# A change to a kernel

A Trainium2 kernel in raw Bass. Each change is traced through the code before it is run; then its result is given, and at the end why.

## The inputs

The reference program's inputs, by name, type and shape:

~~~text
x: float32 [128, 512]
src: int32 [2176]
dst: int32 [2176]
L0_gnn_W: float32 [8, 512, 64]
L0_gnn_a: float32 [8, 128, 1]
L0_ffn_r_w1: float32 [512, 128]
L0_ffn_r_b1: float32 [128]
L0_ffn_r_w2: float32 [128, 3]
L0_ffn_r_b2: float32 [3]
L0_ffn_wq0: float32 [512, 512]
L0_ffn_wk0: float32 [512, 512]
L0_ffn_wv0: float32 [512, 512]
L0_ffn_wo0: float32 [512, 512]
L0_ffn_wq1: float32 [512, 512]
L0_ffn_wk1: float32 [512, 256]
L0_ffn_wv1: float32 [512, 256]
L0_ffn_wo1: float32 [512, 512]
L0_ffn_wq2: float32 [512, 512]
L0_ffn_wk2: float32 [512, 64]
L0_ffn_wv2: float32 [512, 64]
L0_ffn_wo2: float32 [512, 512]
L1_gnn_norm1_g: float32 [512]
L1_gnn_norm1_b: float32 [512]
L1_gnn_norm2_g: float32 [512]
L1_gnn_norm2_b: float32 [512]
L1_gnn_W_conv: float32 [512, 512]
L1_gnn_b_conv: float32 [512]
L1_gnn_Wq: float32 [512, 512]
L1_gnn_Wk: float32 [512, 512]
L1_gnn_Wv: float32 [512, 512]
L1_gnn_Wo: float32 [512, 512]
L1_gnn_proj: float32 [256, 64]
L1_ffn_w_q: float32 [512, 512]
L1_ffn_keys: float32 [8, 256, 2, 32]
L1_ffn_weight_down_embed: float32 [2048, 512]
L1_ffn_weight_up_embed: float32 [2048, 512]
L2_gnn_virt_h: float32 [1, 512]
L2_gnn_virt_edge_index: int32 [2, 1]
L2_gnn_Wq: float32 [512, 512]
L2_gnn_Wk: float32 [512, 512]
L2_gnn_Wv: float32 [512, 512]
L2_gnn_bn_gamma: float32 [512]
L2_gnn_bn_beta: float32 [512]
L2_ffn_gate_Wk: float32 [512, 512]
L2_ffn_gate_bk: float32 [512]
L2_ffn_expert_queries: float32 [8, 512]
L2_ffn_Wqkv: float32 [8, 1536, 512]
L2_ffn_bqkv: float32 [8, 1536]
L2_ffn_Wo: float32 [8, 512, 512]
L2_ffn_bo: float32 [8, 512]
L2_ffn_g1: float32 [8, 512]
L2_ffn_be1: float32 [8, 512]
L2_ffn_W1: float32 [8, 64, 512]
L2_ffn_bf1: float32 [8, 64]
L2_ffn_W2: float32 [8, 512, 64]
L2_ffn_bf2: float32 [8, 512]
L2_ffn_g2: float32 [8, 512]
L2_ffn_be2: float32 [8, 512]
L3_gnn_W1: float32 [512, 512]
L3_gnn_b1: float32 [512]
L3_gnn_W2: float32 [512, 512]
L3_gnn_b2: float32 [512]
L3_gnn_W3: float32 [512, 512]
L3_gnn_b3: float32 [512]
L3_ffn_router_w: float32 [512, 8]
L3_ffn_router_b: float32 [8]
L3_ffn_Wi: float32 [8, 512, 2048]
L3_ffn_Wh: float32 [8, 512, 2048]
L3_ffn_b: float32 [8, 2048]
L3_ffn_Wo: float32 [8, 512, 512]
L3_ffn_bo: float32 [8, 512]
~~~

## The kernel

This version passes the check below. Parts that the changes do not touch are left out, as marked.

~~~python
from contextlib import ExitStack
import concourse.bass as bass
from concourse import mybir
F32 = mybir.dt.float32
BF16 = mybir.dt.bfloat16
I32 = mybir.dt.int32
U32 = mybir.dt.uint32
ALU = mybir.AluOpType
ACT = mybir.ActivationFunctionType
AX = mybir.AxisListType
P = 128
D = 512
CH = D // P
H = 8
DH = D // H
EDGES_PER_PARTITION = 2176 // P
EPS = 1e-5
# ... lines 18 to 24 left out
PICKS = TOPK * TOPK
# ... lines 26 to 30 left out
N1G, N1B, N2G, N2B, BCONV, BNG, BNB, GATEB, GCNB1, GCNB2 = range(10)
DENSE_USED = {
# ... lines 33 to 39 stand in the diff
}
DENSE = list(DENSE_USED)
SLOTS = 6
STEPS = {
# ... lines 44 to 52 left out
                           ("route_selected", 1), ("gcn_deg_ready", 1), ("adjacency_ready", 2), ("mean_sd_ready", 1),
                           ("gcn_sd_ready", 1)],
# ... lines 55 to 61 stand in the diff
                         ("perf_kv_ready", 2), ("perf_q_t_ready0", 1), ("perf_ctx_ready", 1), ("perf_ctx_t_ready0", 1)],
# ... lines 63 to 69 stand in the diff
    "exph_scalar_steps": [("exph_q_ready", 1), ("exph_exp_ready", 2), ("exph_v_ready", 1), ("gate_keys_ready", 1),
                          ("gate_exp_ready", 1), ("router_exp_ready", 1)],
# ... lines 72 to 81 left out
def build(nc, A, out):
    ctx = ExitStack()
    signals = {}
    def sig(name):
        name = STEP_BASE.get(name, (name, 0))[0]
        if name not in signals:
            signals[name] = ctx.enter_context(nc.semaphore(name))
        return signals[name]
    def at(name, value):
        return sig(name), STEP_BASE.get(name, (name, 0))[1] + value
    with ctx:
        def sb(name, shape, dt=F32):
            return ctx.enter_context(nc.sbuf_tensor(name, shape, dt))
        ps = ctx.enter_context(nc.psum_tensor("ps", [P, 8, 512], F32))
# ... lines 96 to 112 left out
        gcn_b3 = sb("gcn_b3", [P, D])
# ... lines 114 to 118 left out
        ident = sb("ident", [P, P])
# ... lines 120 to 140 left out
        z_t = sb("z_t", [P, CH, P])
        acc = sb("acc", [P, D])
        qk_t = sb("qk_t", [P, 2 * CH, P])
        v = sb("v", [P, H * (DH + 1)])
        prob_store = sb("prob_store", [P, 4 * 4 * (DH + 1)])
        prob = prob_store[:, 0:H * P].rearrange("p (h n) -> p h n", h=H)
        prob_t = sb("prob_t", [P, H, P])
        ctxv = sb("ctxv", [P, D])
        ctx_t = sb("ctx_t", [P, CH, P])
# ... lines 150 to 152 left out
        h1_t = sb("h1_t", [F2 + 1, P])
        h2 = sb("h2", [P, D])
# ... lines 155 to 160 stand in the diff
        bn_st = sb("bn_st", [P, CH, 6])
        bn_mv = sb("bn_mv", [P, CH, 2])
# ... lines 163 to 166 left out
        nmax = sb("nmax", [P, H])
        nmax_s = sb("nmax_s", [P, H])
        rsum = sb("rsum", [P, H])
        rinv = sb("rinv", [P, H])
        s_cat = sb("s_cat", [P, 40])
        gat_l = sb("gat_l", [40, P])
        gat_r = sb("gat_r", [40, H, P])
# ... lines 174 to 186 left out
        picksum = sb("picksum", [P, H])
        pickinv = sb("pickinv", [P, H])
# ... lines 189 to 206 left out
        for n, name in enumerate(DENSE):
            so_far[n % SLOTS] += 32 if name == "peer_tables" else 16
# ... lines 209 to 213 left out
        peer_down = slot("peer_tables")[:, 0:CH * PICKS].rearrange("p (c n) -> p c n", c=CH)
        peer_up = slot("peer_tables")[:, CH * PICKS:CH * PICKS + 2 * D].rearrange("p (c n) -> p c n", c=2)
        heads_v = v[:, :].rearrange("p (h e) -> p h e", h=H)
# ... lines 217 to 226 left out
        def bank(b):
            return ps[:, b, :]
        def bank_heads(b):
            return ps[:, b, :].rearrange("p (h d) -> p h d", h=H)
        def ctx_half(copy, a):
            r = slice(DH * a, DH * a + DH)
# ... lines 233 to 239 left out
        def _(sp):
            def load_dense(name):
# ... lines 242 to 246 left out
                if name == "peer_tables":
                    sp.dma_start(peer_down, A["peer_down"][:, :, 0:PICKS]).then_inc(s, 16)
                    sp.dma_start(peer_up, A["peer_up"][0:PICKS, :].rearrange("(c p) n -> p c n", p=P)).then_inc(s, 16)
# ... lines 250 to 279 left out
            sp.dma_start(gcn_b3[:], A["gcn_b3"].broadcast_to([P, D])).then_inc(sig("late_params_landed"), 16)
# ... lines 281 to 288 left out
            first = CH * P
            sp.dma_start(ew[:, 0, 0:first], A["gqa_wq"][variant][:, 0:first]).then_inc(sig("gqa_wq_first_landed"), 16)
            sp.dma_start(ew[:, 0, first:CH * D], A["gqa_wq"][variant][:, first:]).then_inc(sig("gqa_wq_landed"), 16)
            for k, name in enumerate(("wk", "wv", "wo"), 1):
# ... lines 293 to 299 stand in the diff
            def reload_wqk(n):
                sp.wait_ge(*at("l2_qk_projected", n * 2 - 2))
# ... lines 302 to 336 left out
            sp.wait_ge(*at("x_updated", SUBLAYERS))
# ... lines 338 to 340 left out
        def _(pool):
            pool.memset(ident[:], 0.0).then_inc(sig("pool_cleared"), 1)
# ... lines 343 to 347 left out
            pool.affine_select(out=ident[:], in_=ident[:], compare_op=ALU.not_equal, fill=1.0, base=0,
                               pattern=[[-1, P]], channel_multiplier=1).then_inc(sig("const_ready"), 1)
            pool.wait_ge(*at("const_ready", 3))
            for p0 in (0, 32):
                if p0:
                    pool.wait_ge(*at("gat_r_ready", 1))
                pool.affine_select(out=gat_r[p0:p0 + H], in_=gat_r[p0:p0 + H], compare_op=ALU.not_equal,
                                   fill=1.0, base=0, pattern=[[-1, H], [0, P]], channel_multiplier=1) \
                    .then_inc(sig("gat_r_ready"), 1)
            pool.wait_ge(*at("gat_r_ready", 2))
            def layer_norm_rstd(k):
                pool.wait_ge(*at("ln_var_ready", k + 1))
                pool.tensor_tensor(ln_rstd[:], ln_var[:], minus_half[:, 0:1], ALU.pow).then_inc(sig("ln_rstd_ready"), 1)
# ... lines 361 to 400 left out
            def inner_norms(n, first):
                pool.wait_ge(*at("l2_var_ready", n * 2 + first))
                pool.tensor_tensor(ln_rstd[:], ln_var[:], minus_half[:, 0:1], ALU.pow).then_inc(sig("l2_rstd_ready"), 1)
            pool.wait_ge(*at("y_ready", 12))
# ... lines 405 to 420 left out
        def _(act):
            for tile, name in ((src_i[:], "src"), (dst_i[:], "dst")):
                act.dma_start(tile, A[name]).then_inc(sig("edges_landed"), 16)
            act.preload_act_table(ACT.Exp)
            def layer_norm_t(k):
                for half in range(2):
                    act.wait_ge(*at("y_transposed", 2 * k + half + 1))
# ... lines 428 to 441 left out
            nc.scalar.copy(v[:, 0:D], bank(0)).then_inc(sig("gat_h_ready"), 1)
            act.wait_ge(*at("gat_scored", 1))
            for a in range(2):
                nc.scalar.mul(wide[:, a, 0:512], bank(3 + a), 0.2).then_inc(sig("gat_leak_ready"), 1)
# ... lines 446 to 451 left out
            nc.scalar.copy(prob_t[:, 4:8, :].rearrange("p h n -> p (h n)"), bank(6)).then_inc(sig("gat_prob_t_ready1"), 1)
# ... lines 453 to 460 left out
            nc.scalar.copy(qk_t[:, 0:CH, :].rearrange("p c n -> p (c n)"), bank(0)).then_inc(sig("gqa_q_ready"), 1)
            exps("gqa_max_ready", "gqa_exps_ready", 0, DH ** -0.5)
            act.wait_ge(*at("gqa_prob_transposed", 2))
            nc.scalar.copy(prob_t[:, 4:8, :].rearrange("p h n -> p (h n)"), bank(7)).then_inc(sig("gqa_prob_t_ready1"), 1)
            act.wait_ge(*at("gqa_attended", 1))
            nc.scalar.copy(ctx_t[:].rearrange("p c n -> p (c n)"), bank(4)).then_inc(sig("gqa_ctx_t_ready"), 1)
# ... lines 467 to 482 left out
            nc.scalar.copy(ctxv[:], bank(3)).then_inc(sig("conv_h_ready"), 1)
# ... lines 484 to 487 left out
            nc.scalar.copy(prob_t[:, 4:8, :].rearrange("p h n -> p (h n)"), bank(5)).then_inc(sig("perf_q_t_ready1"), 1)
# ... lines 489 to 493 left out
            act.wait_ge(*at("perf_ctx_transposed", 1))
            ctx_half(nc.scalar.copy, 1).then_inc(sig("perf_ctx_t_ready1"), 1)
            layer_norm_t(3)
            act.wait_ge(*at("peer_q_projected", 2))
# ... lines 498 to 504 left out
            def diagonal(k):
# ... lines 506 to 508 left out
                nc.scalar.mul(x1_t[:, 1, :], ident[:], pickinv[:, 2 * k + 1:2 * k + 2]).then_inc(sig("peer_diag_ready1"), 1)
# ... lines 510 to 519 left out
            nc.scalar.copy(qk_t[:, 0:CH, :].rearrange("p c n -> p (c n)"), bank(0)).then_inc(sig("exph_q_ready"), 1)
# ... lines 521 to 533 left out
            def prob_t_copy(n):
                act.wait_ge(*at("l2_prob_transposed", n * 2 + 2))
                nc.scalar.copy(prob_t[:, 4:8, :].rearrange("p h n -> p (h n)"), bank(6)).then_inc(sig("l2_prob_t_ready1"), 1)
            def expert_act(n, b, has_next, has_second):
                act.wait_ge(*at("l2_attended", n + 1))
                nc.scalar.copy(ctx_t[:].rearrange("p c n -> p (c n)"), bank(b)).then_inc(sig("l2_ctx_t_ready"), 1)
# ... lines 540 to 545 left out
                nc.scalar.copy(x1_t[:].rearrange("p c n -> p (c n)"), bank(7)).then_inc(sig("l2_x1_t_ready"), 1)
# ... lines 547 to 552 left out
                nc.scalar.activation(h2[:], bank(7), ACT.Gelu).then_inc(sig("l2_h2_ready"), 1)
# ... lines 554 to 574 left out
            for k in range(3):
                act.wait_ge(*at("gcn_h_projected", 2 * k + 1))
                nc.scalar.copy(ctxv[:, 0:D // 2], ps[:, 0, 0:D // 2]).then_inc(sig("gcn_h_ready0"), 1)
                if k < 2:
                    act.wait_ge(*at("gcn_mixed", 2 * k + 1))
# ... lines 580 to 586 left out
            def lstm_act(n):
                for j, (tile, bias, scale, first) in enumerate((
# ... lines 589 to 593 left out
                    for c in range(CH):
                        last = nc.scalar.activation(tile[:, c, :], ps[:, j, c * P:(c + 1) * P], ACT.Tanh,
                                                    bias=bias[:, bass.ds(n * 16 + (first + c), 1)], scale=scale)
# ... lines 597 to 603 left out
        def _(pe):
            def weights(name):
                pe.wait_ge(*at(f"dense_landed{DENSE.index(name) % SLOTS}", landed[name]))
            def keep_clock(b, times=8):
                for _ in range(times):
                    pe.matmul(ps[:, b, 3 * P:4 * P], ident[:], ident[:], start=True, stop=True)
            def layer_norm_transpose(k):
                for half in range(2):
                    pe.wait_ge(*at("y_ready", 2 * k + half + 1))
                    for c in range(2):
                        f = (2 * half + c) * P
                        last = pe.transpose(ps[:, 7 - half, c * P:(c + 1) * P], y[:, f:f + P], ident[:])
                    last.then_inc(sig("y_transposed"), 1)
            def project_term(b, in_t, w, c):
                return pe.matmul(bank(b), in_t[:, c, :], w[:, c, :], start=(c == 0), stop=(c == CH - 1))
            def project(b, in_t, w):
                for c in range(CH):
                    last = project_term(b, in_t, w, c)
                return last
            def project_t(b, in_t, w, chunks=CH, first=0, n=P):
                for m in range(chunks):
                    for c in range(CH):
                        last = pe.matmul(ps[:, b, m * n:(m + 1) * n], w[:, c, (first + m) * P:(first + m + 1) * P],
                                         in_t[:, c, 0:n], start=(c == 0), stop=(c == CH - 1))
                return last
            def scores(done):
                for g in range(4):
                    for a in range(2):
                        r = slice(DH * a, DH * a + DH)
# ... lines 633 to 636 left out
            def transpose_half(ready, done, n, a, b):
                pe.wait_ge(*at(ready, n * 2 + (a + 1)))
                for g in range(4):
                    last = pe.transpose(ps[:, b, g * P:(g + 1) * P], prob[:, 4 * a + g, :], ident[:])
                last.then_inc(sig(done), 1)
            def attend(b, ready0, ready1, n):
                for a in range(2):
                    pe.wait_ge(*at((ready0, ready1)[a], n + 1))
                for g in range(4):
                    for a in range(2):
                        h = 2 * g + a
# ... lines 648 to 653 stand in the diff
                return last
            pe.wait_ge(*at("const_ready", 3))
# ... lines 656 to 659 left out
            last = project(0, y_t, matrix("l0_W"))
# ... lines 661 to 667 left out
            pe.transpose(ps[0:40, 1, 0:P], s_cat[:], ident[:]).then_inc(sig("gat_s_transposed"), 1)
# ... lines 669 to 673 left out
            for h in range(H):
                if h >= 4:
                    pe.wait_ge(*at("gat_prob_ready", h + 1))
                last = pe.transpose(ps[:, 5 + h // 4, h % 4 * P:(h % 4 + 1) * P], prob[:, h, :], ident[:])
# ... lines 678 to 680 left out
            for h in range(H):
# ... lines 682 to 686 left out
            for c in range(CH):
                if c % 2 == 0:
                    pe.wait_ge(*at("y_ready", 3 + c // 2))
# ... lines 690 to 700 left out
            pe.transpose(ps[:, 5, 0:P], cnt_sd[:], ident[:]).then_inc(sig("counts_transposed"), 1)
            pe.wait_ge(*at("adjacency_ready", 2))
            pe.transpose(ps[:, 6, 0:P], mean_ds[:], ident[:])
            pe.transpose(ps[:, 6, P:2 * P], gcn_ds[:], ident[:]).then_inc(sig("adjacency_transposed"), 1)
            def selected_weights(name):
                pe.wait_ge(*at(f"gqa_{name}_landed", 16))
                k = ("wq", "wk", "wv", "wo").index(name)
                return ew[:, 0, k * CH * D:(k + 1) * CH * D].rearrange("p (c n) -> p c n", c=CH)
# ... lines 709 to 717 left out
            project_t(1, y_t, selected_weights("wk")).then_inc(sig("gqa_k_projected"), 1)
            wv = selected_weights("wv")
# ... lines 720 to 725 left out
            last.then_inc(sig("gqa_v_projected"), 1)
            for a in range(2):
# ... lines 728 to 738 stand in the diff
            project_t(3, y_t, matrix("perf_wk")).then_inc(sig("perf_qk_projected"), 1)
            pe.wait_ge(*at("perf_rows_ready", 1))
            weights("perf_wv")
            project(1, x1_t, matrix("perf_wv")).then_inc(sig("perf_v_projected"), 1)
# ... lines 743 to 755 left out
            pe.transpose(ps[0:4, 2, P:2 * P], small[:, 4:8], ident[:]).then_inc(sig("perf_kmax_transposed"), 1)
            performer_products(0)
            pe.wait_ge(*at("perf_kmax_rows_ready", 1))
            pe.matmul(ps[:, 2, 2 * P:2 * P + 4], perf_r[:].rearrange("g a n -> g (a n)"), ident[0:4, 0:4],
                      start=True, stop=True).then_inc(sig("perf_kmax_spread"), 1)
            pe.wait_ge(*at("bn_out_ready", CH))
            weights("conv")
            project(3, z_t, matrix("conv")).then_inc(sig("conv_h_projected"), 1)
# ... lines 764 to 773 left out
            for g in range(4):
                for m in range(2):
                    s = 2 * g + m
                    last = pe.transpose(ps[:, 4 + s // 4, s % 4 * P:(s % 4 + 1) * P],
                                        wide[:, 0, g * PERF_M + m * P:g * PERF_M + (m + 1) * P], ident[:])
# ... lines 779 to 796 left out
            for a in range(2):
                r = slice(DH * a, DH * a + DH)
                for g in range(4):
                    last = pe.matmul(ps[r, a, g * PERF_N:(g + 1) * PERF_N], ctxv[r, g * DH:(g + 1) * DH], ident[r, r],
                                     start=True, stop=True)
            last.then_inc(sig("perf_ctx_transposed"), 1)
            pe.wait_ge(*at("perf_ctx_t_ready0", 1))
            pe.wait_ge(*at("perf_ctx_t_ready1", 1))
            weights("perf_wo")
# ... lines 806 to 818 stand in the diff
            pe.wait_ge(*at("peer_q_ready", 1))
            pe.wait_ge(*at("late_params_landed", 160))
            for r in range(4):
                rows = slice(32 * r, 32 * r + 32)
# ... lines 823 to 826 left out
            weights("peer_tables")
            pe.wait_ge(*at("peer_q_rest_ready", 1))
            for m in range(2):
                for c in range(CH):
                    last = pe.matmul(ps[:, 5, m * P:(m + 1) * P], peer_down[:, c, m * P:(m + 1) * P], qk_t[:, c, :],
# ... lines 832 to 837 stand in the diff
                    last = pe.matmul(ps[:, 6 + m, 0:P], peer_pick[:, h % 4, m * P:(m + 1) * P], x1_t[:, h % 2, :],
# ... lines 839 to 850 stand in the diff
            project_t(1, y_t, matrix("exph_wk")).then_inc(sig("exph_k_projected"), 1)
            weights("exph_wv")
# ... lines 853 to 855 left out
            for a in range(2):
                r = slice(DH * a, DH * a + DH)
# ... lines 858 to 868 left out
                    last = pe.matmul(ps[:, 5 + a, g * (DH + 1):(g + 1) * (DH + 1)], prob_t[:, 4 * a + g, :],
                                     heads_v[:, 2 * g + a, :], start=True, stop=True)
# ... lines 871 to 883 stand in the diff
                        last = pe.matmul(ps[:, 0, m * P:(m + 1) * P], l2_wqk(u)[:, c, m * P:(m + 1) * P],
                                         y_t[:, c, :], start=(c == 0), stop=(c == CH - 1))
                if m == CH - 1:
                    last.then_inc(sig("l2_qk_projected"), 1)
            def expert_k(u, parts):
                for m in parts:
# ... lines 890 to 894 left out
            def expert_v(u, parts):
                for c in parts:
# ... lines 897 to 903 left out
            def probs_t(n, parts):
                for a in parts:
# ... lines 906 to 911 left out
            def expert_o(n, u, it):
                pe.wait_ge(*at("l2_ctx_t_ready", n + 1))
                pe.wait_ge(*at(f"l2_wo_landed{u}", it * 16 + 16))
                for half in range(2):
                    for c in range(CH):
                        last = pe.matmul(ps[:, 5 + half, 0:D // 2], ctx_t[:, c, :],
                                         wo_of(u)[:, c, half * D // 2:(half + 1) * D // 2],
                                         start=(c == 0), stop=(c == CH - 1))
                    last.then_inc(sig("l2_o_projected"), 1)
            def x1_transposes(n):
                for c in range(CH):
                    if c % 2 == 0:
                        pe.wait_ge(*at("l2_x1_ready", n * 2 + (c // 2 + 1)))
                    last = pe.transpose(ps[:, 7, c * P:(c + 1) * P], x1[:, c * P:(c + 1) * P], ident[:])
# ... lines 926 to 932 left out
            def expert_h2(n, u):
                pe.wait_ge(*at("l2_h1_ready", n + 1))
                pe.matmul(bank(7), h1_t[:], ew2[:, u, :], start=True, stop=True).then_inc(sig("l2_h2_projected"), 1)
# ... lines 936 to 960 left out
            for c in range(CH):
                last = pe.matmul(ps[:, 5, 0:E], z_t[:, c, :], eq_t[:, c, :], start=(c == 0), stop=(c == CH - 1))
# ... lines 963 to 970 left out
            pe.transpose(ps[0:E, 7, 0:P], gated[:], ident[:]).then_inc(sig("gated_transposed"), 1)
            expert_v(0, (2, 3))
            pe.wait_ge(*at("gated_t_ready", 1))
            pe.matmul(bank(7), gated_t[:], be2[:], start=True, stop=True).then_inc(sig("be2_shared"), 1)
# ... lines 975 to 998 left out
            for k in range(3):
                weights(f"gcn_w{k + 1}")
                for half in range(2):
                    for c in range(CH):
                        if k and half == 0 and c % 2 == 0:
                            pe.wait_ge(*at(f"gcn_z_ready{c // 2}", k))
                        last = pe.matmul(ps[:, 2 * half, 0:D // 2], (z_t if k else y_t)[:, c, :],
# ... lines 1006 to 1011 stand in the diff
                        for c in range(2):
                            last = pe.matmul(ps[:, 1 + 2 * half, c * P:(c + 1) * P],
                                             ctxv[:, (2 * half + c) * P:(2 * half + c + 1) * P], gcn_sd[:],
# ... lines 1015 to 1025 stand in the diff
                                           (l3_wgo(u), CH, "l3_wgo_landed"))[j]
                    if j < 2:
# ... lines 1028 to 1030 left out
                    project_t(j, y_t, w, first=first).then_inc(sig("l3_gates_projected"), 1)
            def lstm_out(n, u, it):
# ... lines 1033 to 1036 left out
                project(3 + u, h_t[u], wo_of(u)).then_inc(sig("l3_o_projected"), 1)
# ... lines 1038 to 1043 left out
            pe.transpose(ps[0:E, 5, 0:P], gated[:], ident[:]).then_inc(sig("lstm_gated_transposed"), 1)
            lstm_gates(0, 0, 0, (2,))
            pe.wait_ge(*at("lstm_gated_t_ready", 1))
            pe.matmul(bank(7), gated_t[:], lstm_bo[:], start=True, stop=True).then_inc(sig("lstm_bo_shared"), 1)
# ... lines 1048 to 1055 left out
        def _(dve):
            settle = dve.drain
            def layer_norm(k):
                settle()
                dve.bn_stats(ln_st[:], x[:])
                settle()
                dve.bn_aggr(ln_mv[:], ln_st[:])
                settle()
                dve.tensor_scalar_add(ln_var[:], ln_mv[:, 1:2], EPS).then_inc(sig("ln_var_ready"), 1)
                dve.wait_ge(*at("ln_rstd_ready", k + 1))
# ... lines 1066 to 1071 stand in the diff
                    dve.bn_stats(bn_st[:, c, :], in_t[:, c, :])
            def batch_norm(k, in_t, gamma, beta):
                settle()
                for c in range(CH):
                    dve.bn_aggr(bn_mv[:, c, :], bn_st[:, c, :])
                settle()
                dve.tensor_scalar_add(bn_var[:], bn_mv[:, :, 1], EPS).then_inc(sig("bn_var_ready"), 1)
# ... lines 1079 to 1084 left out
                dve.tensor_tensor(bn_shift[:], cols[:, beta, :], bn_shift[:], ALU.subtract)
                settle()
                for c in range(CH):
                    dve.tensor_scalar(z_t[:, c, :], in_t[:, c, :], bn_scale[:, c:c + 1], bn_shift[:, c:c + 1],
                                      ALU.mult, ALU.add).then_inc(sig("bn_out_ready"), 1)
            def maxima(scored, done, n, scale):
                for a in range(2):
                    s = slice(4 * a, 4 * a + 4)
# ... lines 1093 to 1096 left out
            def normalise(exps_done, done, n, halves=range(2)):
                for a in halves:
                    s = slice(4 * a, 4 * a + 4)
# ... lines 1100 to 1110 left out
            layer_norm(0)
# ... lines 1112 to 1117 left out
            for k, ends in enumerate((src_f, dst_f)):
# ... lines 1119 to 1124 left out
            for k in range(2):
                dve.tensor_tensor(wide[:, k, 0:D], bank(0), attn_a[:, k, :], ALU.mult)
            settle()
            for k in range(2):
                dve.tensor_reduce(s_cat[:, 32 * k:32 * k + H], wide[:, k, 0:D].rearrange("p (h d) -> p h d", h=H),
# ... lines 1130 to 1133 left out
            dve.tensor_copy(gat_l[0:H], ps[0:H, 1, 0:P]).then_inc(sig("gat_lr_ready"), 1)
# ... lines 1135 to 1156 left out
            dve.tensor_copy(prob_t[:, 0:4, :].rearrange("p h n -> p (h n)"), bank(5)).then_inc(sig("gat_prob_t_ready0"), 1)
# ... lines 1158 to 1161 left out
            dve.tensor_tensor(ctxv[:].rearrange("p (h d) -> p h d", h=H), bank_heads(0),
                              rinv[:].unsqueeze(2).broadcast_to([P, H, DH]), ALU.mult)
# ... lines 1164 to 1168 left out
            dve.scalar_tensor_tensor(x[:], t1[:], small[:, 2:3], x[:], ALU.mult, ALU.add).then_inc(sig("x_updated"), 1)
            layer_norm(1)
# ... lines 1171 to 1191 left out
            dve.tensor_tensor(gcn_ds[:], ps[:, 5, 0:P], ident[:], ALU.add)
# ... lines 1193 to 1205 left out
            dve.tensor_copy(qk_t[:, CH:, :].rearrange("p c n -> p (c n)"), bank(1)).then_inc(sig("gqa_k_ready"), 1)
# ... lines 1207 to 1209 left out
            dve.tensor_copy(v[:, 0:D], bank(2)).then_inc(sig("gqa_v_ready"), 1)
            dve.wait_ge(*at("gqa_prob_transposed", 1))
            dve.tensor_copy(prob_t[:, 0:4, :].rearrange("p h n -> p (h n)"), bank(5)).then_inc(sig("gqa_prob_t_ready0"), 1)
            dve.wait_ge(*at("gqa_attended", 1))
            dve.memset(v[:], 0.0)
            settle()
# ... lines 1216 to 1224 stand in the diff
                            y_t[:, :, 0:PERF_N].unsqueeze(2).broadcast_to([P, CH, 2, PERF_N])).then_inc(sig("perf_rows_ready"), 1)
            dve.wait_ge(*at("params_landed", 48))
# ... lines 1227 to 1229 left out
            for a in range(2):
                r = slice(DH * a, DH * a + DH)
# ... lines 1232 to 1252 left out
            dve.scalar_tensor_tensor(small[:, 20:24], ps[:, 0, 4:8], -0.5, small[:, 12:16], ALU.mult, ALU.subtract) \
# ... lines 1254 to 1257 left out
            dve.scalar_tensor_tensor(small[:, 16:20], ps[:, 0, 0:4], -0.5, small[:, 8:12], ALU.mult, ALU.subtract) \
# ... lines 1259 to 1267 left out
            dve.tensor_copy(prob_t[:, 0:4, :].rearrange("p h n -> p (h n)"), bank(4)).then_inc(sig("perf_q_t_ready0"), 1)
            dve.wait_ge(*at("conv_t_ready", 1))
            dve.tensor_tensor(ctx_t[:], ctx_t[:], y_t[:], ALU.add)
            dve.wait_ge(*at("perf_attended", 1))
            halves = [slice(DH * a, DH * a + DH) for a in range(2)]
            num = [ps[r, 4:8:3, 0:4 * (DH + 1)].rearrange("p b (g a e) -> p b g a e", g=2, a=2)[:, :, :, a, :]
                   for a, r in enumerate(halves)]
            for a, r in enumerate(halves):
# ... lines 1276 to 1280 left out
            for a, r in enumerate(halves):
# ... lines 1282 to 1285 left out
            dve.wait_ge(*at("perf_ctx_transposed", 1))
            ctx_half(dve.tensor_copy, 0).then_inc(sig("perf_ctx_t_ready0"), 1)
            for half in range(2):
                dve.wait_ge(*at("perf_o_projected", half + 1))
                dve.tensor_tensor(ctx_t[:, 2 * half:2 * half + 2, :], ctx_t[:, 2 * half:2 * half + 2, :],
# ... lines 1291 to 1299 stand in the diff
            def search(k):
                tops, picks = [], []
                if k < H // 2:
# ... lines 1303 to 1334 left out
                if tops:
                    two = slice(2 * k % 4, 2 * k % 4 + 2)
# ... lines 1337 to 1345 left out
            for k in range(H // 2 + 1):
                search(k)
            settle()
            weight_sums(H // 2 - 1)
            dve.wait_ge(*at("peer_head_added", H))
            dve.wait_ge(*at("peer_gelu_ready", 1))
# ... lines 1352 to 1360 stand in the diff
            clip = 5.0 * DH ** 0.5
            for a in range(2):
                dve.wait_ge(*at("exph_scored", a + 1))
                dve.tensor_scalar(prob[:, 4 * a:4 * a + 4, :].rearrange("p h n -> p (h n)"), bank(3 + a), -clip, clip,
                                  ALU.max, ALU.min).then_inc(sig("exph_clipped"), 1)
            for a in range(2):
                s = slice(4 * a, 4 * a + 4)
# ... lines 1368 to 1370 left out
            dve.wait_ge(*at("exph_attended", 1))
# ... lines 1372 to 1381 left out
            dve.wait_ge(*at("exph_h_transposed", 1))
# ... lines 1383 to 1391 stand in the diff
                dve.max_index(gidx[:], gtop[:], gate8[:])
# ... lines 1393 to 1401 left out
            def v_bias(n, u, it):
                dve.wait_ge(*at(f"l2_rows_landed{u}", it * 16 + 16))
                dve.wait_ge(*at("l2_v_projected", n + 1))
                dve.tensor_tensor(v[:, 0:D], bank(2), erows[:, u, BV, :], ALU.add).then_inc(sig("l2_v_ready"), 1)
            def statistics(rows):
                settle()
                dve.bn_stats(ln_st[:], rows[:])
                aggregate(ln_st[:])
            def aggregate(stats):
                settle()
                dve.bn_aggr(ln_mv[:], stats)
                settle()
                dve.tensor_scalar_add(ln_var[:], ln_mv[:, 1:2], EPS).then_inc(sig("l2_var_ready"), 1)
            def prob_t_copy(n):
                dve.wait_ge(*at("l2_prob_transposed", n * 2 + 1))
                dve.tensor_copy(prob_t[:, 0:4, :].rearrange("p h n -> p (h n)"), bank(5)).then_inc(sig("l2_prob_t_ready0"), 1)
            def expert_dve(n, u, next_it, has_next, has_second):
# ... lines 1419 to 1423 left out
                for half in range(2):
                    r = slice(half * D // 2, (half + 1) * D // 2)
                    dve.wait_ge(*at("l2_o_projected", n * 2 + (half + 1)))
                    dve.tensor_tensor(t1[:, r], ps[:, 5 + half, 0:D // 2], erows[:, u, BO, r], ALU.add)
                    settle()
                    dve.bn_stats(half_st[:, half, :], t1[:, r])
                aggregate(half_st[:])
                dve.scalar_tensor_tensor(x1[:], t1[:], ln_mv[:, 0:1], erows[:, u, G1, :], ALU.subtract, ALU.mult)
                settle()
                dve.wait_ge(*at("l2_rstd_ready", n * 2 + 1))
                for half in (slice(0, D // 2), slice(D // 2, D)):
                    dve.scalar_tensor_tensor(x1[:, half], x1[:, half], ln_rstd[:], erows[:, u, BE1, half], ALU.mult,
# ... lines 1436 to 1447 left out
                dve.scalar_tensor_tensor(t1[:], t1[:], ln_mv[:, 0:1], erows[:, u, G2, :], ALU.subtract, ALU.mult)
                dve.wait_ge(*at("l2_rstd_ready", n * 2 + 2))
                dve.tensor_tensor(rg[:], ln_rstd[:], gated[:, bass.ds(n, 1)], ALU.mult)
                settle()
                dve.scalar_tensor_tensor(acc[:] if has_next else x[:], t1[:], rg[:], acc[:], ALU.mult, ALU.add) \
                    .then_inc(sig("l2_expert_added" if has_next else "x_updated"), 1)
# ... lines 1454 to 1484 left out
            dve.tensor_tensor(acc[:], x[:], bank(7), ALU.add).then_inc(sig("l2_h2_ready"), 1)
# ... lines 1486 to 1488 left out
            expert_dve(E - 2, 0, E // 2 - 1, True, False)
# ... lines 1490 to 1496 stand in the diff
                dve.tensor_copy(ctxv[:, D // 2:], ps[:, 2, 0:D // 2]).then_inc(sig("gcn_h_ready1"), 1)
                if k < 2:
                    dve.wait_ge(*at("gcn_mixed", 2 * k + 2))
                    for c in range(2):
# ... lines 1501 to 1512 stand in the diff
            settle()
# ... lines 1514 to 1537 left out
            def lstm_add(n, u):
                settle()
                dve.wait_ge(*at("l3_o_projected", n + 1))
                dve.scalar_tensor_tensor(acc[:], bank(3 + u), gate8[:, bass.ds(n, 1)], acc[:], ALU.mult, ALU.add) \
# ... lines 1542 to 1548 left out
            dve.tensor_tensor(acc[:], x[:], bank(7), ALU.add)
# ... lines 1550 to 1558 left out
            dve.scalar_tensor_tensor(acc[:], bank(4), gate8[:, E - 1:E], acc[:], ALU.mult, ALU.add) \
                .then_inc(sig("x_updated"), 1)
def lay_out(inputs):
    import numpy as np
    a = {k: np.asarray(v) for k, v in inputs.items()}
    def by_partition(w):
        s = w.shape
        w = w.reshape(*s[:-2], s[-2] // P, P, s[-1])
        return np.moveaxis(w, -3, -2)
    def columns(w):
        return np.moveaxis(w.reshape(*w.shape[:-1], -1, P), -1, 0)
    swap = lambda w: np.swapaxes(w, -1, -2)
    o = {"x": a["x"], "src": a["src"].reshape(P, -1), "dst": a["dst"].reshape(P, -1)}
    o["l0_W"] = by_partition(a["L0_gnn_W"].transpose(1, 0, 2).reshape(D, D))
    o["gat_a"] = a["L0_gnn_a"].reshape(H, 2, DH).transpose(1, 0, 2).reshape(2, D)
    for k in ("wq", "wk", "wv", "wo"):
# ... lines 1575 to 1631 left out
~~~

## The check

Each version is built for the chip and then run in the instruction-level simulator with its race detector on. The run must end, and the outputs must be finite and agree with the reference within bounds. A version can fail by a data race, a semaphore race, a deadlock, NaN or inf, wrong values, a read of memory that it has not written, or a refusal by the build. The simulator fills memory that was never written with NaN and refuses most reads of bytes that still belong to an earlier tile.

## Change 1, to the kernel above

~~~diff
--- before.py
+++ after.py
@@ -33,7 +33,7 @@
     "l0_W": ("gat_h_projected", 1),
     "perf_wq": ("perf_qk_projected", 1), "perf_wk": ("perf_qk_projected", 1), "perf_wv": ("perf_v_projected", 1),
     "conv": ("conv_h_projected", 1), "perf_wo": ("perf_o_projected", 2),
-    "peer_wq": ("peer_q_projected", 2), "peer_tables": ("peer_up_projected", 1),
+    "peer_wq": ("peer_q_projected", 2), "peer_tables": ("residual_summed", 8),
     "exph_wq": ("exph_q_projected", 1), "exph_wk": ("exph_k_projected", 1), "exph_wv": ("exph_v_projected", 1),
     "gate_wk": ("gate_keys_projected", 1),
     "gcn_w1": ("gcn_h_projected", 2), "gcn_w2": ("gcn_h_projected", 4), "gcn_w3": ("gcn_h_projected", 6),
@@ -55,7 +55,7 @@
     "gps_tensor_steps": [("perf_qk_projected", 1), ("perf_v_projected", 1), ("perf_k_products", 1), ("perf_diag_summed", 1),
                          ("perf_kmax_transposed", 1), ("perf_q_products", 1), ("perf_kmax_spread", 1), ("conv_h_projected", 1),
                          ("perf_kv_done", 1), ("perf_q_transposed", 1), ("conv_mixed", 1), ("perf_attended", 1),
-                         ("perf_ctx_transposed", 1), ("perf_o_projected", 2), ("gps_out_transposed", 1)],
+                         ("perf_ctx_transposed", 1), ("perf_o_projected", 2)],
     "gps_vector_steps": [("perf_rows_ready", 1), ("perf_t_scaled", 2), ("perf_t_ready", 1), ("perf_sq_ready", 1),
                          ("perf_kmax_ready", 1), ("perf_kmax_rows_ready", 1), ("perf_bias_ready1", 1),
                          ("perf_qmax_ready", 1), ("perf_bias_ready0", 1), ("perf_features_ready", 2),
@@ -63,7 +63,7 @@
     "gps_scalar_steps": [("perf_v_ready", 1), ("perf_exp_ready", 2), ("conv_h_ready", 1), ("perf_kv_ready_act", 2),
                          ("perf_q_t_ready1", 1), ("conv_t_ready", 1), ("perf_ctx_t_ready1", 1)],
     "exph_tensor_steps": [("exph_q_projected", 1), ("exph_k_projected", 1), ("exph_scored", 2), ("exph_v_projected", 1),
-                          ("exph_attended", 1), ("exph_h_transposed", 1), ("exph_out_transposed", 1),
+                          ("exph_attended", 1), ("exph_h_transposed", 1),
                           ("gate_keys_projected", 1), ("gate_scored", 1), ("gated_transposed", 1), ("be2_shared", 1)],
     "exph_vector_steps": [("exph_k_ready", 1), ("exph_clipped", 2), ("exph_weights_ready", 2), ("exph_h_ready", 1),
                           ("gate_max_ready", 1), ("gated_ready", 1), ("gated_t_ready", 1)],
@@ -155,6 +155,7 @@
         big = sb("big", [P, 2 * H * P])
         ln_st = sb("ln_st", [P, 6])
         half_st = sb("half_st", [P, 2, 6])
+        part_st = sb("part_st", [P, 4, 6])
         ln_mv = sb("ln_mv", [P, 2])
         ln_var = sb("ln_var", [P, 1])
         ln_rstd = sb("ln_rstd", [P, 1])
@@ -293,7 +294,7 @@
                 sp.dma_start(ew[:, 0, k * CH * D:(k + 1) * CH * D], A[f"gqa_{name}"][variant]) \
                     .then_inc(sig(f"gqa_{name}_landed"), 16)
             load_l2_rows(1, 1)
-            sp.wait_ge(*at("gqa_o_projected", 1))
+            sp.wait_ge(*at("residual_summed", 2))
             load_l2(0, 0)
             for name in DENSE[SLOTS + 1:]:
                 load_dense(name)
@@ -648,6 +649,25 @@
                         last = pe.matmul(ps[DH * a:DH * a + DH, b, g * P:(g + 1) * P], v[:, h * DH:(h + 1) * DH],
                                          prob_t[:, 4 * a + g, :], start=True, stop=True)
                 return last
+            def residual_first(banks, updated):
+                pe.wait_ge(*at("x_updated", updated))
+                for half, b in enumerate(banks):
+                    pe.matmul(ps[:, b, 0:D // 2], ident[:], x[:, half * D // 2:(half + 1) * D // 2], start=True, stop=False)
+            def residual_project(banks, in_t, w, chunks):
+                for half, b in enumerate(banks):
+                    for c in range(chunks):
+                        last = pe.matmul(ps[:, b, 0:D // 2], in_t[:, c, :], w[:, c, half * D // 2:(half + 1) * D // 2],
+                                         start=False, stop=(c == chunks - 1))
+                    last.then_inc(sig("residual_summed"), 1)
+            def residual_quarters(banks, updated):
+                pe.wait_ge(*at("x_updated", updated))
+                for c, b in enumerate(banks):
+                    pe.matmul(ps[:, b, 0:P], ident[:], x[:, c * P:(c + 1) * P], start=True, stop=False)
+            def residual_transposed(banks, first):
+                for c, b in enumerate(banks):
+                    pe.wait_ge(*at("bn_out_ready", first + c + 1))
+                    pe.matmul(ps[:, b, 0:P], z_t[:, c, :], ident[:], start=False, stop=True) \
+                        .then_inc(sig("residual_summed"), 1)
             def transpose_rows(b, rows):
                 for c in range(CH):
                     last = pe.transpose(ps[:, b, c * P:(c + 1) * P], rows[:, c * P:(c + 1) * P], ident[:])
@@ -728,11 +748,13 @@
                 transpose_half("gqa_prob_ready", "gqa_prob_transposed", 0, a, 5 + 2 * a)
             pe.wait_ge(*at("gqa_v_ready", 1))
             attend(4, "gqa_prob_t_ready0", "gqa_prob_t_ready1", 0).then_inc(sig("gqa_attended"), 1)
+            residual_first((2, 3), 1)
             pe.wait_ge(*at("gqa_ctx_t_ready", 1))
-            project(6, ctx_t, selected_weights("wo")).then_inc(sig("gqa_o_projected"), 1)
+            residual_project((2, 3), ctx_t, selected_weights("wo"), CH)
             keep_clock(7)
             layer_norm_transpose(2)
             pe.wait_ge(*at("y_t_ready", 3))
+            pe.wait_ge(*at("x_updated", 2))
             weights("perf_wq")
             project_t(0, y_t, matrix("perf_wq"))
             weights("perf_wk")
@@ -806,13 +828,12 @@
             for half in range(2):
                 project_t(3 + 2 * half, x1_t, matrix("perf_wo"), chunks=2, first=2 * half) \
                     .then_inc(sig("perf_o_projected"), 1)
-            for c in range(CH):
-                pe.wait_ge(*at("bn_out_ready", 1 * CH + c + 1))
-                last = pe.transpose(ps[:, 2, c * P:(c + 1) * P], z_t[:, c, :], ident[:])
-            last.then_inc(sig("gps_out_transposed"), 1)
+            residual_quarters((0, 1, 2, 4), 2)
+            residual_transposed((0, 1, 2, 4), 1 * CH)
             keep_clock(6)
             layer_norm_transpose(3)
             pe.wait_ge(*at("y_t_ready", 4))
+            pe.wait_ge(*at("x_updated", 3))
             weights("peer_wq")
             project_t(0, y_t, matrix("peer_wq"), chunks=2).then_inc(sig("peer_q_projected"), 1)
             project_t(5, y_t, matrix("peer_wq"), chunks=2, first=2).then_inc(sig("peer_q_projected"), 1)
@@ -832,6 +853,8 @@
                                      start=(c == 0), stop=(c == CH - 1))
             last.then_inc(sig("peer_down_projected"), 1)
             for h in range(H):
+                if h == H - 2:
+                    residual_first((0, 1), 3)
                 pe.wait_ge(*at("peer_masked", h + 1))
                 pe.wait_ge(*at(f"peer_diag_ready{h % 2}", h // 2 + 1))
                 for m in range(2):
@@ -839,12 +862,11 @@
                                      start=(h == 0), stop=(h == H - 1))
                 last.then_inc(sig("peer_head_added"), 1)
             pe.wait_ge(*at("peer_weights_ready", 1))
-            for m in range(2):
-                last = pe.matmul(bank(0), z_t[:, m, :], peer_up[:, m, :], start=(m == 0), stop=(m == 1))
-            last.then_inc(sig("peer_up_projected"), 1)
+            residual_project((0, 1), z_t, peer_up, 2)
             keep_clock(7)
             layer_norm_transpose(4)
             pe.wait_ge(*at("y_t_ready", 5))
+            pe.wait_ge(*at("x_updated", 4))
             weights("exph_wq")
             project_t(0, y_t, matrix("exph_wq")).then_inc(sig("exph_q_projected"), 1)
             weights("exph_wk")
@@ -871,13 +893,12 @@
             last.then_inc(sig("exph_attended"), 1)
             pe.wait_ge(*at("exph_h_ready", 1))
             transpose_rows(0, ctxv).then_inc(sig("exph_h_transposed"), 1)
-            for c in range(CH):
-                pe.wait_ge(*at("bn_out_ready", 2 * CH + c + 1))
-                last = pe.transpose(ps[:, 1, c * P:(c + 1) * P], z_t[:, c, :], ident[:])
-            last.then_inc(sig("exph_out_transposed"), 1)
+            residual_quarters(range(1, 5), 4)
+            residual_transposed(range(1, 5), 2 * CH)
             keep_clock(7)
             layer_norm_transpose(5)
             pe.wait_ge(*at("y_t_ready", 6))
+            pe.wait_ge(*at("x_updated", 5))
             def expert_q(u, parts):
                 for m in parts:
                     for c in range(CH):
@@ -1006,6 +1027,9 @@
                                          matrix(f"gcn_w{k + 1}")[:, c, half * D // 2:(half + 1) * D // 2],
                                          start=(c == 0), stop=(c == CH - 1))
                     last.then_inc(sig("gcn_h_projected"), 1)
+                if k == 2:
+                    pe.wait_ge(*at("gcn_x_ready", 1))
+                    residual_first((1, 3), 6)
                 for half in range(2):
                     pe.wait_ge(*at(f"gcn_h_ready{half}", k + 1))
                     if k < 2:
@@ -1015,11 +1039,12 @@
                                              start=True, stop=True)
                     else:
                         last = pe.matmul(ps[:, 1 + 2 * half, 0:D // 2], gcn_sd[:], ctxv[:, half * D // 2:(half + 1) * D // 2],
-                                         start=True, stop=True)
-                    last.then_inc(sig("gcn_mixed"), 1)
+                                         start=False, stop=True)
+                    last.then_inc(sig("gcn_mixed" if k < 2 else "residual_summed"), 1)
             keep_clock(7)
             layer_norm_transpose(7)
             pe.wait_ge(*at("y_t_ready", 8))
+            pe.wait_ge(*at("x_updated", 7))
             def lstm_gates(n, u, it, gates=range(3)):
                 for j in gates:
                     w, first, landed_by = ((l3_wi(u), 0, "l3_wi_landed"), (l3_wgo(u), 0, "l3_wgo_landed"),
@@ -1066,6 +1091,25 @@
                 for half in (slice(0, D // 2), slice(D // 2, D)):
                     dve.tensor_scalar(y[:, half], x[:, half], ln_mv[:, 0:1], ln_rstd[:], ALU.subtract, ALU.mult) \
                         .then_inc(sig("y_ready"), 1)
+            def residual_halves(banks):
+                return [ps[:, b, 0:D // 2] for b in banks]
+            def residual_norm(k, summed, parts, halves):
+                for n, part in enumerate(parts):
+                    dve.wait_ge(*at("residual_summed", summed + n + 1))
+                    dve.bn_stats(part_st[:, n, :], part)
+                settle()
+                dve.bn_aggr(ln_mv[:], part_st[:, 0:len(parts), :])
+                settle()
+                dve.tensor_scalar_add(ln_var[:], ln_mv[:, 1:2], EPS).then_inc(sig("ln_var_ready"), 1)
+                dve.wait_ge(*at("ln_rstd_ready", k + 1))
+                shaped = lambda tile, half, src: tile[:, half * D // 2:(half + 1) * D // 2] if len(src.shape) == 2 else \
+                    tile[:, half * D // 2:(half + 1) * D // 2].rearrange("p (b n) -> p b n", b=2)
+                for half, src in enumerate(halves):
+                    dve.tensor_scalar(shaped(y, half, src), src, ln_mv[:, 0:1], ln_rstd[:], ALU.subtract, ALU.mult) \
+                        .then_inc(sig("y_ready"), 1)
+                for half, src in enumerate(halves):
+                    last = dve.tensor_copy(shaped(x, half, src), src)
+                last.then_inc(sig("x_updated"), 1)
             def node_statistics(in_t, chunks=range(CH)):
                 settle()
                 for c in chunks:
@@ -1216,9 +1260,7 @@
             for a in range(2):
                 last = dve.memset(pair_v[DH * a:DH * a + DH, :, a, DH:DH + 1], 1.0)
             last.then_inc(sig("v_cleared"), 1)
-            dve.wait_ge(*at("gqa_o_projected", 1))
-            dve.tensor_tensor(x[:], x[:], bank(6), ALU.add).then_inc(sig("x_updated"), 1)
-            layer_norm(2)
+            residual_norm(2, 0, residual_halves((2, 3)), residual_halves((2, 3)))
             dve.memset(qk_t[:], 0.0)
             dve.wait_ge(*at("y_t_ready", 3))
             dve.tensor_copy(x1_t[:].rearrange("p c (a n) -> p c a n", a=2),
@@ -1291,9 +1333,7 @@
                                   ps[:, 3 + 2 * half, 0:2 * P].rearrange("p (c n) -> p c n", c=2), ALU.add)
                 node_statistics(ctx_t, (2 * half, 2 * half + 1))
             batch_norm(1, ctx_t, N2G, N2B)
-            dve.wait_ge(*at("gps_out_transposed", 1))
-            dve.tensor_tensor(x[:], x[:], bank(2), ALU.add).then_inc(sig("x_updated"), 1)
-            layer_norm(3)
+            residual_norm(3, 2, [ps[:, b, 0:P] for b in (0, 1, 2, 4)], [ps[:, 0:2, 0:P], ps[:, 2:5:2, 0:P]])
             dve.wait_ge(*at("peer_q_projected", 1))
             dve.tensor_scalar(qk_t[:, 0:2, :].rearrange("p c n -> p (c n)"), ps[:, 0, 0:2 * P], (1.0 + EPS) ** -0.5, None,
                               ALU.mult).then_inc(sig("peer_q_ready"), 1)
@@ -1352,9 +1392,7 @@
             for m in range(2):
                 last = dve.tensor_tensor(z_t[:, m, :], ps[:, 6 + m, 0:P], x1_t[:, 2 + m, :], ALU.mult)
             last.then_inc(sig("peer_weights_ready"), 1)
-            dve.wait_ge(*at("peer_up_projected", 1))
-            dve.tensor_tensor(x[:], x[:], bank(0), ALU.add).then_inc(sig("x_updated"), 1)
-            layer_norm(4)
+            residual_norm(4, 6, residual_halves((0, 1)), residual_halves((0, 1)))
             dve.memset(heads_v[:, :, DH:DH + 1], 1.0)
             dve.wait_ge(*at("exph_k_projected", 1))
             dve.tensor_copy(qk_t[:, CH:, :].rearrange("p c n -> p (c n)"), bank(1)).then_inc(sig("exph_k_ready"), 1)
@@ -1383,9 +1421,7 @@
             dve.tensor_tensor(ctx_t[:], y_t[:], bank_chunks(0), ALU.add)
             node_statistics(ctx_t)
             batch_norm(2, ctx_t, BNG, BNB)
-            dve.wait_ge(*at("exph_out_transposed", 1))
-            dve.tensor_tensor(x[:], x[:], bank(1), ALU.add).then_inc(sig("x_updated"), 1)
-            layer_norm(5)
+            residual_norm(5, 8, [ps[:, 1 + c, 0:P] for c in range(CH)], [ps[:, 1 + c:3 + c, 0:P] for c in (0, 2)])
             def top2():
                 dve.max(gtop[:], gate8[:])
                 settle()
@@ -1490,7 +1526,7 @@
             expert_dve(E - 1, 1, None, False, False)
             layer_norm(6)
             settle()
-            dve.tensor_tensor(x[:], x[:], gcn_b3[:], ALU.add)
+            dve.tensor_tensor(x[:], x[:], gcn_b3[:], ALU.add).then_inc(sig("gcn_x_ready"), 1)
             settle()
             for k in range(3):
                 dve.wait_ge(*at("gcn_h_projected", 2 * k + 2))
@@ -1501,12 +1537,7 @@
                         last = dve.tensor_scalar(z_t[:, 2 + c, :], ps[:, 3, c * P:(c + 1) * P],
                                                  cols[:, GCNB1 + k, 2 + c:3 + c], 0.0, ALU.add, ALU.max)
                     last.then_inc(sig("gcn_z_ready1"), 1)
-            for half in range(2):
-                r = slice(half * D // 2, (half + 1) * D // 2)
-                dve.wait_ge(*at("gcn_mixed", 5 + half))
-                last = dve.tensor_tensor(x[:, r], x[:, r], ps[:, 1 + 2 * half, 0:D // 2], ALU.add)
-            last.then_inc(sig("x_updated"), 1)
-            layer_norm(7)
+            residual_norm(7, 12, residual_halves((1, 3)), residual_halves((1, 3)))
             dve.tensor_scalar(lstm_hb[:], lstm_b[:], 0.5, None, ALU.mult).then_inc(sig("lstm_hb_ready"), 1)
             dve.wait_ge(*at("router_scored", 1))
             dve.tensor_tensor(gate8[:], ps[:, 6, 0:E], router_b[:], ALU.add)
~~~

### Trace

1. Hunks in order.
 - Tables: slot reuse for `peer_tables` now waits `residual_summed` 8; `gps_out_transposed` and `exph_out_transposed` leave their lists.
 - `part_st` [P,4,6] is added. SP's `load_l2(0, 0)` now waits `residual_summed` 2.
 - PE gains `residual_first`, `residual_project`, `residual_quarters` and `residual_transposed`.
 - PE uses: GQA banks 2,3; GPS banks 0,1,2,4; peer banks 0,1; exph banks 1-4; GCN banks 1,3. Each block is followed by a new `x_updated` wait.
 - DVE gains `residual_norm`, which replaces five add-plus-`layer_norm` pairs. `gcn_x_ready` is new.

2. Do the counts agree? PE increments `residual_summed` 2 in GQA (2), 4 in GPS (6), 2 in peer (8), 4 in exph (12) and 2 in GCN (14). DVE calls use bases 0, 2, 6, 8, 12 with 2, 4, 2, 4, 2 parts, so the last waits are 2, 6, 8, 12, 14. SP's 2 means both `wo` halves were consumed; 8 means `peer_up` was read. One engine increments, in order, so no wait can be met by a foreign increment. The name is in no printed STEPS list, so its base is 0.

3. Do the lists still add up? Removing `gps_out_transposed` drops the last entry. `exph_out_transposed` drops a middle one, and its increment goes too, so `gate_keys_projected` starts one lower consistently. `gcn_mixed` now reaches 4; DVE waits `2 * k + 2` only for k<2, so 2 and 4; ACT waits 1 and 3. Whether it or `gqa_o_projected` sits in a left-out list is not shown.

4. Does moving `x_updated` after `y_ready` make a cycle? In `residual_norm`, DVE waits `residual_summed`, then Pool's `ln_rstd_ready` k+1, writes y, copies x and increments. PE meets `x_updated` 2 only after `y_t_ready` 3, which needs y alone. The earlier `residual_first((2, 3), 1)` needs update 1, from GAT. Values 2, 3, 4, 6 for the later residual terms are the preceding sublayers. No cycle. `ln_var_ready` still rises once for each k from 0 to 7.

5. GQA: are banks 2 and 3 free? Bank 2 held V; DVE's `tensor_copy(v[:, 0:D], bank(2))` raises `gqa_v_ready`, on which PE waited before `attend`. If scores are in bank 3, their readers precede `gqa_prob_ready`, awaited for both halves by `transpose_half`. Each bank then carries one group: `start=True` on columns 0-255, then four `start=False` matmuls. The Trainium skill's PSUM page says `first_mm` clears bits of the whole bank on the quadrants written, so a second group opened there with `start=True` while the first is open would be fatal; there is none, and `keep_clock(7)` is in bank 7.

6. GPS: `residual_quarters((0, 1, 2, 4), 2)` runs before the `bn_out_ready` waits, earlier than the removed transposes. Could DVE or ACT still read those banks? Banks 0 and 1 carry `perf_ctx_transposed`, read by the two `ctx_half` copies; PE waits both `perf_ctx_t_ready` signals. Bank 4 is read through `num = ps[r, 4:8:3, ...]`, before DVE's later copy that raises `perf_ctx_t_ready0`. Earlier bank 2 reads on DVE also precede its copy in its queue. What remains afterwards is the DVE reads of banks 3 and 5, disjoint. Closed by the two `perf_ctx_t_ready` waits.

7. GPS arithmetic: `matmul(ps[:, b, 0:P], z_t[:, c, :], ident[:])` gives z_t[c].T, added to x columns cP..cP+P. For c=0 bank 0, c=2 bank 2, c=3 bank 4. DVE reads `ps[:, 0:2, 0:P]` and `ps[:, 2:5:2, 0:P]`, banks 0,1 and 2,4, and `shaped` makes [P,2,128] destinations: the same order. While DVE runs `bn_stats` on bank 0, PE writes bank 1; never the same bank, because each wait is n+1.

8. Peer: `residual_first((0, 1), 3)` stands at h=6, before `peer_masked` 7. Does DVE still read bank 0 or 1? Bank 0's `peer_q` copy raised `peer_q_ready`, awaited. The destinations of the row scores are left out; bank 1 is a plausible one, read by `search`. At h=5 PE waited `peer_masked` 6 and `peer_diag_ready1` 3. That diagonal, `diagonal(2)`, needs the sums of heads 4 and 5. The call `weight_sums(H // 2 - 1)` after the loop suggests that `weight_sums(2)` runs in `search(4)`, after the top search of heads 6 and 7. The hidden lines leave some doubt, but the printed shape supports the order. The head groups in banks 6 and 7 stay open in other banks.

9. `residual_project((0, 1), z_t, peer_up, 2)` sums m=0,1 over 256-column halves, as the removed 512-column pair did. `peer_weights_ready` still precedes it.

10. Exph: banks 1-4. K in bank 1 was copied before `exph_k_ready`; `bank(3 + a)` was clipped by DVE before the probabilities; V precedes attention. PE waited `exph_h_ready`, after all those DVE reads. Bank 0, still read by DVE, is not touched. Final halves cover banks 1,2 and 3,4.

11. GCN: at k=2, PE waited `gcn_z_ready0` 2 (c=0) and `gcn_z_ready1` 2 (c=2), so the ACT reader of bank 1 and the DVE reader of bank 3 are done. x plus `gcn_b3` raises `gcn_x_ready`, awaited before `residual_first((1, 3), 6)`. The mixing matmul then has `start=False`, one per half. The bias is in x exactly once, since the norm later overwrites x by the copied sum.

12. Does DVE overwrite x while PE reads it? The x matmuls precede the matmul that raises `residual_summed` on PE, and the TensorEngine page says MATMULs complete in program order. The copy to x comes after the last of those waits.

13. Same-engine hazards in `residual_norm`: `part_st` is written, `settle()`, aggregated, `settle()`, then `ln_mv` read. `ln_rstd` comes through Pool's semaphore. The lost opening `settle` guarded x, now not read there. y and x writes have different destinations. Later DVE reads of x stand behind further settles (`top2`, the GCN block's own `settle`).

14. Could PE overwrite a bank that DVE is still copying to x? Between summation and the `x_updated` wait PE only runs `keep_clock` and `layer_norm_transpose`, in banks 6 and 7; no residual uses them. The waits 2, 3, 4, 5, 7 precede the next projections.

15. Legality: DVE reads PSUM with one PSUM tensor input, float32, 256 or 128 elements per statistic; `half_st` already has the [P,2,6] aggregate shape. `part_st` adds 96 bytes per partition.

16. Forecast: no fault is found in the printed lines. The riskiest access is the early write to banks 0 and 1 at h=6, ordered by the `peer_diag_ready1` 3 wait at h=5. A bank race there is the leading alternative; the expectation is a pass.

Verdict before the run: it passes the check (chance of passing: 84 in 100).

### Result

The version passed the check. It also gave the right result on a Trainium2 chip.

## Why change 1 passed

A near version failed with a data race:

~~~text
PsumBankConflict: PSUM bank conflict (core 0): PE WRITE(ps) and the earlier DVE READ(ps) both use PSUM bank 3, partitions 0-31, and nothing orders them: the earlier instruction is DVE instruction #128 and engine PE is only synchronized with DVE instructions through #127.
Prior Instruction I-2463 : DVE TensorTensor wait:S[gps_tensor_steps]>=14 out=[dt.float32@ctx_t_set:[[512, 128], [1, 256]]] in=[dt.float32@ctx_t_set:[[512, 128], [1, 256]], dt.float32@ps_set+1536:[[4096, 128], [1, 256]]] op=AluOpType.add 
[cut]
~~~

From that version to this one:

~~~diff
--- before.py
+++ after.py
@@ -660,12 +660,12 @@
                                          start=False, stop=(c == chunks - 1))
                     last.then_inc(sig("residual_summed"), 1)
-            def residual_quarters(b, updated):
+            def residual_quarters(banks, updated):
                 pe.wait_ge(*at("x_updated", updated))
-                for c in range(CH):
-                    pe.matmul(ps[:, b + c, 0:P], ident[:], x[:, c * P:(c + 1) * P], start=True, stop=False)
-            def residual_transposed(b, first):
-                for c in range(CH):
+                for c, b in enumerate(banks):
+                    pe.matmul(ps[:, b, 0:P], ident[:], x[:, c * P:(c + 1) * P], start=True, stop=False)
+            def residual_transposed(banks, first):
+                for c, b in enumerate(banks):
                     pe.wait_ge(*at("bn_out_ready", first + c + 1))
-                    pe.matmul(ps[:, b + c, 0:P], z_t[:, c, :], ident[:], start=False, stop=True) \
+                    pe.matmul(ps[:, b, 0:P], z_t[:, c, :], ident[:], start=False, stop=True) \
                         .then_inc(sig("residual_summed"), 1)
             def transpose_rows(b, rows):
@@ -829,6 +829,6 @@
                 project_t(3 + 2 * half, x1_t, matrix("perf_wo"), chunks=2, first=2 * half) \
                     .then_inc(sig("perf_o_projected"), 1)
-            residual_quarters(0, 2)
-            residual_transposed(0, 1 * CH)
+            residual_quarters((0, 1, 2, 4), 2)
+            residual_transposed((0, 1, 2, 4), 1 * CH)
             keep_clock(6)
             layer_norm_transpose(3)
@@ -894,6 +894,6 @@
             pe.wait_ge(*at("exph_h_ready", 1))
             transpose_rows(0, ctxv).then_inc(sig("exph_h_transposed"), 1)
-            residual_quarters(1, 4)
-            residual_transposed(1, 2 * CH)
+            residual_quarters(range(1, 5), 4)
+            residual_transposed(range(1, 5), 2 * CH)
             keep_clock(7)
             layer_norm_transpose(5)
@@ -1334,5 +1334,5 @@
                 node_statistics(ctx_t, (2 * half, 2 * half + 1))
             batch_norm(1, ctx_t, N2G, N2B)
-            residual_norm(3, 2, [ps[:, c, 0:P] for c in range(CH)], [ps[:, c:c + 2, 0:P] for c in (0, 2)])
+            residual_norm(3, 2, [ps[:, b, 0:P] for b in (0, 1, 2, 4)], [ps[:, 0:2, 0:P], ps[:, 2:5:2, 0:P]])
             dve.wait_ge(*at("peer_q_projected", 1))
             dve.tensor_scalar(qk_t[:, 0:2, :].rearrange("p c n -> p (c n)"), ps[:, 0, 0:2 * P], (1.0 + EPS) ** -0.5, None,
~~~

The place most likely to break is the GPS residual, where `residual_quarters` opens PSUM groups on PE before the `bn_out_ready` waits of `residual_transposed`. Just earlier PE filled banks 3 and 5 with `project_t(3 + 2 * half, ...)`, and DVE reads them afterwards through `ps[:, 3 + 2 * half, 0:2 * P]`. Nothing on PE waits for those reads at that point. The call `residual_quarters((0, 1, 2, 4), 2)` keeps out of both banks. Banks 0 and 1 are released by `perf_ctx_t_ready0` and `perf_ctx_t_ready1`, which PE awaited; bank 4's `num` read precedes the first of these in DVE's queue. `residual_norm` reads the same four banks, `ps[:, 0:2, 0:P]` and `ps[:, 2:5:2, 0:P]`, in column order.

The near version called `residual_quarters(0, 2)`, so c=3 wrote bank 3. Its message names exactly that pair: a PE write in bank 3 and the DVE add into `ctx_t` waiting on `gps_tensor_steps` at 14, with PE synchronized only through DVE instruction #127, one short of #128. The rule, from the PSUM page, is that two engines must be ordered per bank and quadrant, whatever columns they touch; the message names bank 3 and partitions 0-31, one such quadrant.

The trace in hindsight. Step 6 decided it: it set banks 0, 1, 2 and 4 against DVE's reads of 3 and 5 and called them disjoint, which is the difference from the near version. Steps 2, 4, 7 and 12 recount correctly: totals 2, 6, 8, 12, 14. Step 8 rested on left-out lines for the readers of banks 0 and 1 and on a guess about `weight_sums(2)`; the pass settles that doubt for the simulator, and the stated chip result was right as well. Step 2 took the base of `residual_summed` as 0 from the printed lists alone, and step 3 left open whether `gqa_o_projected` or `gcn_mixed` stands in an unprinted list; the pass shows the counts work. Steps 5, 6 and 10 also relied on unprinted earlier bank readers, and step 11 on ACT's unprinted reader of bank 1.

To carry over. When a change starts an accumulation group earlier than the code it replaces, list for each bank the last reader on another engine and the wait on PE that covers it, and keep out of a bank still being read even at other columns.
